# A change to a kernel

A Trainium2 kernel in raw Bass. Each change is traced through the code before it is run; then its result is given, and at the end why.

## The inputs

From the reference program:

~~~python
kernel_name = 'mk_sandwich_d2_jaxref_r4_6a3e81'
~~~

The reference program's inputs, by name, type and shape:

~~~text
L0_attn_x: float32 [8, 1024, 256]
L0_attn_Wq: float32 [256, 256]
L0_attn_bq: float32 [256]
L0_attn_Wk: float32 [256, 256]
L0_attn_bk: float32 [256]
L0_attn_Wv: float32 [256, 256]
L0_attn_bv: float32 [256]
L0_attn_Wo: float32 [256, 256]
L0_attn_bo: float32 [256]
L0_ffn_router_w: float32 [16, 256]
L0_ffn_correction_bias: float32 [16]
L0_ffn_gate_w: float32 [16, 256, 64]
L0_ffn_up_w: float32 [16, 256, 64]
L0_ffn_down_w: float32 [16, 64, 256]
L0_ffn_shared_gate_w: float32 [512, 256]
L0_ffn_shared_up_w: float32 [512, 256]
L0_ffn_shared_down_w: float32 [256, 512]
L1_attn_fw_in_w: float32 [1024, 256]
L1_attn_fw_conv_w: float32 [512, 1, 4]
L1_attn_fw_conv_b: float32 [512]
L1_attn_fw_xproj_w: float32 [48, 512]
L1_attn_fw_dt_w: float32 [512, 16]
L1_attn_fw_dt_b: float32 [512]
L1_attn_fw_Alog: float32 [512, 16]
L1_attn_fw_Dp: float32 [512]
L1_attn_fw_out_w: float32 [256, 512]
L1_attn_bw_in_w: float32 [1024, 256]
L1_attn_bw_conv_w: float32 [512, 1, 4]
L1_attn_bw_conv_b: float32 [512]
L1_attn_bw_xproj_w: float32 [48, 512]
L1_attn_bw_dt_w: float32 [512, 16]
L1_attn_bw_dt_b: float32 [512]
L1_attn_bw_Alog: float32 [512, 16]
L1_attn_bw_Dp: float32 [512]
L1_attn_bw_out_w: float32 [256, 512]
L1_attn_proj_w: float32 [256, 512]
L1_attn_proj_b: float32 [256]
L1_attn_ln_w: float32 [256]
L1_attn_ln_b: float32 [256]
L1_ffn_fast_b: float32 [16, 16]
L1_ffn_w_fc: float32 [1024, 256]
L1_ffn_w_proj: float32 [256, 1024]
L1_ffn_u: float32 [1024, 16]
L1_ffn_v: float32 [16, 256]
L1_ffn_gate: float32 []
~~~

## The kernel

This version passes the check below. Parts that the changes do not touch are left out, as marked.

~~~python
from contextlib import ExitStack
import concourse.bass as bass
import numpy as np
from concourse import mybir
F32 = mybir.dt.float32
BF16 = mybir.dt.bfloat16
ALU = mybir.AluOpType
ACT = mybir.ActivationFunctionType
AX = mybir.AxisListType
P = 128
NSEQ, T, C = 8, 1024, 256
KC = C // P
NT = T // P
CH = 512
NCH = T // CH
H, D = 16, 16
NE, HE = 16, 64
NG, PG = 4, 4
TOPK, TOPG = 4, 2
HS = 512
NJ = (NE * HE + HS) // P
DI, DS, DTR, TAPS = 512, 16, 16, 4
NDI = DI // P
MC = 256
# ... lines 25 to 28 left out
XR = XC[-1] + DS
HF, RANK = 1024, 16
NF = HF // P
EPS = 1e-5
PARTS = 3
# ... lines 34 to 37 left out
class Phase:
    def __init__(self, nc, names, also=()):
        self.nc, self.names, self.also = nc, names.split(), also
    def __enter__(self):
        self.stack = ExitStack()
        self.sems = [self.stack.enter_context(self.nc.semaphore(n)) for n in self.names]
# ... lines 44 to 50 left out
def build(nc, a, out):
    ctx = ExitStack()
    with ctx:
        def sb(name, shape, dt=F32):
            return ctx.enter_context(nc.sbuf_tensor(name, shape, dt))
        xt = sb("xt", [P, NT, C])
        PAD = TAPS - 1
        xnp = sb("xnp", [P, KC, T + 2 * PAD])
        xnT = xnp[:, :, PAD:PAD + T]
        ytok = sb("ytok", [P, NT, C])
# ... lines 61 to 85 left out
        mv = sb("mv", [P, NT, 2])
        rstd = sb("rstd", [P, NT])
        gatec = sb("gatec", [P, 1])
        KB = 256
        WORK = 139 * KB
        wk = sb("wk", [P, WORK])
        ps = ctx.enter_context(nc.psum_tensor("ps", [P, 8 * CH], F32))
        def area(at, *shape, dt=F32):
            n = int(np.prod(shape)) // (2 if dt == BF16 else 1)
            assert at + n <= WORK, (at, shape)
            v = wk[:, at:at + n]
            v = v if dt == F32 else v.bitcast(dt)
            names = "abcd"[:len(shape)]
            if len(shape) == 1:
                return v
            return v.rearrange("p (%s) -> p %s" % (" ".join(names), " ".join(names)),
                               **{k: s for k, s in zip(names, shape)})
        def bank(i, n=1):
            return ps[:, i * CH:(i + n) * CH]
# ... lines 105 to 112 left out
        AnT = area(32 * KB, KC, T)
        wqkT = area(131 * KB, KC, 2 * C)
        wvT = area(135 * KB, KC, C)
# ... lines 116 to 122 stand in the diff
        combT = area(84 * KB, T, dt=BF16)
        route = area(88 * KB, 11 * KB)
        RC, NB = 4, 4
# ... lines 126 to 130 left out
        sz = [area((24 + 4 * i) * KB, NDI, MC) for i in range(2)]
        at = 32 * KB
        hb = [area(at + NDI * MC * n, NDI, MC) for n in range(DS)]
# ... lines 134 to 144 stand in the diff
        at += 2 * MC
        Bb = [area(at + NB * MC * i, NB, MC) for i in range(2)]
        WfT = area(0, KC, HF)
        WpT = area(12 * KB, NF, C)
        r2 = [area(64 * KB, NF, CH), area(112 * KB, NF, CH)]
        rl = area(24 * KB, 2, CH)
        o_scr = nc.dram_tensor("o_scr", (H, T, D), F32, kind="Internal").ap()
        wf_scr = nc.dram_tensor("wf_scr", (P, KC, HF), F32, kind="Internal").ap()
        wp_scr = nc.dram_tensor("wp_scr", (P, NF, C), F32, kind="Internal").ap()
        brow_scr = nc.dram_tensor("brow_scr", (PARTS, 3 * C), BF16, kind="Internal").ap()
        sel_scr = nc.dram_tensor("sel_scr", (PARTS * NE, NE // 2, P), BF16, kind="Internal").ap()
        bc_scr = nc.dram_tensor("bc_scr", (2, 2 * DS, MC), F32, kind="Internal").ap()
# ... lines 157 to 181 left out
        with Phase(nc, "loaded spilt halved made parted scaled ternary bit_t bit_c low_mm low_ev comb_mm "
# ... lines 183 to 199 left out
            def _(sp):
                for dst, src in LOADS:
                    sp.dma_start(dst, src).then_inc(loaded, 16)
                for dst, name in ROWS:
                    src = a[name]
# ... lines 205 to 299 left out
            def _(pe):
# ... lines 301 to 304 left out
                for d in range(2):
                    if d:
                        pe.wait_ge(comb_ev, d)
                    for e in range(NDI):
                        for k in range(KC):
                            mm = nc.tensor.matmul(bank(4, 2)[:, e * C:(e + 1) * C], ow[:, d, k, e * P:(e + 1) * P],
# ... lines 311 to 314 left out
                for k in range(KC):
                    for j in range(NF):
                        mm = nc.tensor.transpose(ps[:, (k * NF + j) * P:(k * NF + j + 1) * P],
# ... lines 318 to 320 left out
                for j in range(NF):
                    for k in range(KC):
                        mm = nc.tensor.transpose(ps[:, (j * KC + k) * P:(j * KC + k + 1) * P],
# ... lines 324 to 332 left out
        CT = NT // NCH
        NCLOSE = 8
# ... lines 335 to 339 left out
        def ln_stats(dve, s, src, c, nth, made=None, before=None):
            stat, aggr = s[0:2]
            for i in chunk(c):
                if made:
                    dve.wait_ge(made, i + 1 if before is None else i % CT + before + 1)
                nc.vector.bn_stats(st[:, i, :], src[:, i, :]).then_inc(stat, 1)
            for i in range(CT):
                dve.wait_ge(stat, nth * CT + i + 1)
                nc.vector.bn_aggr(mv[:, c * CT + i, :], st[:, c * CT + i, :]).then_inc(aggr, 1)
        def ln_rstd(pool, s, c, nth):
            aggr, rs_done = s[1:3]
            rs = rstd[:, c * CT:(c + 1) * CT]
            pool.wait_ge(aggr, (nth + 1) * CT)
            nc.gpsimd.tensor_scalar(rs, mv[:, c * CT:(c + 1) * CT, 1], EPS, None, ALU.add).then_inc(rs_done, 1)
            pool.wait_ge(rs_done, 2 * nth + 1)
            nc.gpsimd.tensor_tensor(rs, rs, half[:, c * CT:(c + 1) * CT], ALU.pow).then_inc(rs_done, 1)
        def ln_apply(dve, s, src, c, nth, dst=ytok):
            aggr, rs_done, centred, applied = s[1:5]
            dve.wait_ge(aggr, (nth + 1) * CT)
            dve.wait_ge(rs_done, 2 * (nth + 1))
            for i in chunk(c):
                nc.vector.tensor_scalar(dst[:, i, :], src[:, i, :], mv[:, i, 0:1], rstd[:, i:i + 1],
                                        ALU.subtract, ALU.mult).then_inc(applied, 1)
# ... lines 363 to 375 left out
        def add_residual(pool, s, c, nth, x=xt):
            applied, added = s[4:6]
            for i in range(CT):
                pool.wait_ge(applied, nth * CT + i + 1)
                t = c * CT + i
                nc.gpsimd.tensor_tensor(xt[:, t, :], x[:, t, :], ytok[:, t, :], ALU.add).then_inc(added, 1)
        def xn_tensor(pe, s, c, nth, banks, src=ytok):
            applied, added, xn_t = s[4:7]
            for i in range(CT):
                if nth is not None:
                    pe.wait_ge(applied, nth * CT + i + 1)
                for k in range(KC):
                    mm = nc.tensor.transpose(bank(banks[k])[:, i * P:(i + 1) * P],
                                             src[:, c * CT + i, k * P:(k + 1) * P], ident[:])
            mm.then_inc(xn_t, 1)
        def xn_scalar(act, s, c, nxn, banks):
            xn_t, xn_ready = s[6:8]
            act.wait_ge(xn_t, nxn + 1)
            for k in range(KC):
                nc.scalar.copy(xnT[:, k, c * CH:(c + 1) * CH], bank(banks[k])).then_inc(xn_ready, 1)
# ... lines 396 to 418 left out
        with nc.Fori(0, NSEQ) as seq:
            with Phase(nc, "brow_in moe_in qk_mm v_mm q_ev v_ev qk_prod s_sum mx_made s_sub exp_done es_made "
# ... lines 421 to 460 left out
                def _(pe):
# ... lines 462 to 482 left out
                    for i in range(NT):
# ... lines 484 to 488 left out
                        for d in range(D):
                            mm = nc.tensor.matmul(bank(i % 2)[:, 0:H * H], ident[:], prodS[i % 2][:, d, :],
# ... lines 491 to 494 left out
                    def heads_t(i):
# ... lines 496 to 498 left out
                        for k in range(KC):
                            mm = nc.tensor.transpose(bank(i % 4)[:, k * P:(k + 1) * P], An[:, i, k * P:(k + 1) * P],
# ... lines 501 to 506 left out
                    for i in range(NT):
# ... lines 508 to 512 left out
                        for k in range(KC):
                            mm = nc.tensor.matmul(bank(6 + i % 2)[:, 0:C], AnT[:, k, i * P:(i + 1) * P], woT[:, k, :],
# ... lines 515 to 621 left out
                def _(pool):
# ... lines 623 to 629 left out
                    pool.wait_ge(x_out, 16 * NCH)
# ... lines 631 to 634 left out
            STEPS = [(c, j) for js in (range(NE // 2, NJ), range(NE // 2)) for c in range(NCH) for j in js]
            NSH = NCH * (NJ - NE // 2)
            LAG = 1
            LATE = 1
            UNITS = [(0, c) for c in range(NMC)] + [(1, c) for c in reversed(range(NMC))]
            NU = len(UNITS)
            POOL_STATES = list(range(DS))[POOLED]
            NG4 = DS // NB
            VEC = [m for m in range(DS * NU) if m < DS or m % DS not in POOL_STATES]
            NTH = {m: w for w, m in enumerate(VEC)}
            POOL_SUM = {7: 0, 9: 1, 11: 2}
            FINISH = 2
            def pooled(g):
                return max(g, 0) * NPOOL
            def weighed(g):
# ... lines 650 to 656 stand in the diff
            Z_ACT, XD_ACT, LG_ACT = {0: 0, 1: 1, 2: 2, 3: 3}, 4, {6: 0, 7: 1}
# ... lines 658 to 679 stand in the diff
            CONV = {10: 0, 11: 1, 12: 2, 13: 3}
            SOFT = {8: "abs", 9: "exp", 10: "ln", 11: "less"}
            SILU, SUM, INJ, DIRECT = 15, 10, 13, 1
            NPART = 2 * PARTS - 2
# ... lines 684 to 686 left out
            CLOSE_UNIT = NU - 2
            UP_FIRST, DOWN_FIRST = 2, 4
            FSTEPS = [(c, j) for c in (1, 0) for j in range(NF)]
            FTILES = [c * CT + t for c in (1, 0) for t in range(CT)]
            EXPERTS, MAMBA, BITLINEAR = (
# ... lines 692 to 698 stand in the diff
                sems = list(sems)
                es_ = [sems.pop(0) for _ in EXPERTS.split()]
                ecs = [sems.pop(0) for _ in range(NCLOSE)]
                ms_ = [sems.pop(0) for _ in MAMBA.split()]
                mcs = [sems.pop(0) for _ in range(NCLOSE)]
                fs_ = [sems.pop(0) for _ in BITLINEAR.split()]
                fcs = sems
                (wdn_in, lg_mm, lg_exp, rt, comb_t, comb_ev, g_mm, u_mm, c_mm, sil_done, h_made, hc_made, e_mm,
# ... lines 707 to 713 stand in the diff
                f_added = fcs[5]
                NS = NCH * NJ
                DOWN = {NS - 8: 0, NS - 7: 1, NS - 6: 2, NS - 5: 3}
# ... lines 717 to 760 left out
                def pre_slot(piece):
                    at = 5 if AT[piece] < NFIRST and AT[piece] % 2 == 0 else 6
                    return bank(at)[:, 0:{X: XW, LG: 2 * MC, OUT: MT * C}.get(piece[0], MC)]
                def slot_before(piece):
                    at = AT[piece]
# ... lines 766 to 824 left out
                def _(dve):
# ... lines 826 to 931 left out
                    def conv(g, e):
                        d, c = UNITS[g]
                        x0 = xi0(d)
                        dve.wait_ge(pre_mm, MADE[X, g, e] + 1)
                        x, o = pre_slot((X, g, e)), u_[g % 3][:, e, :]
                        V.tensor_scalar(o, x[:, x0:x0 + MC], convw[:, d, e, TAPS - 1:TAPS], convb[:, d, e:e + 1],
                                        ALU.mult, ALU.add).then_inc(conv_op, 1)
                        for j in range(1, TAPS):
                            nconv[0] += 1
                            dve.wait_ge(conv_op, nconv[0])
                            s = x0 - j if d == 0 else x0 + j
                            V.scalar_tensor_tensor(out=o, in0=x[:, s:s + MC],
                                                   scalar=convw[:, d, e, TAPS - 1 - j:TAPS - j], in1=o,
                                                   op0=ALU.mult, op1=ALU.add)\
                                .then_inc(conv_op if j < TAPS - 1 else conv_done, 1)
# ... lines 947 to 950 left out
                    def scan(m):
# ... lines 952 to 961 left out
                        V.tensor_tensor_scan(h, in_time(d, flat(decay(m))), h, 0.0,
                                             ALU.mult, ALU.add).then_inc(scanned, 1)
                    def weigh(m):
# ... lines 965 to 967 left out
                        if w >= RC:
                            dve.wait_ge(sig, w - RC + 1)
                        V.tensor_tensor(hc[w % RC], hb[m % DS], col(c_row()).broadcast_to([P, NDI, MC]), ALU.mult)\
                            .then_inc(cm, 1)
                    def finish(g):
                        d, z, y = UNITS[g][0], sz[g % 2], bank(0, 2).rearrange("p (e t) -> p e t", t=MC)
                        dve.wait_ge(sig, weighed(g))
                        if g:
                            dve.wait_ge(psig, pooled(g))
                        dve.wait_ge(silu_z, g + 1)
                        V.tensor_tensor(z, y, z, ALU.mult).then_inc(gated, 1)
                    def out_evac(g):
                        d, c = UNITS[g]
                        dve.wait_ge(out_mm, g + 1)
                        y = ytok[:, c * MT:(c + 1) * MT, :]
                        V.tensor_tensor(y, out_slot(g).rearrange("p (a c) -> p a c", c=C),
                                        col(pb[:]).broadcast_to([P, MT, C]) if d == 0 else y, ALU.add)\
                            .then_inc(out_ev, 1)
                    def close_step(c, name, nth, naff):
                        what, level = name[:-1], int(name[-1])
                        if what == "stats":
                            if level == 2:
                                dve.wait_ge(m_added, CT * (naff + 1))
                            ln_stats(dve, mcs, xt if level == 2 else ytok, c, nth + level)
                        elif level == 0:
                            ln_affine(dve, mcs, c, nth, naff)
                        else:
                            ln_apply(dve, mcs, xt if level == 2 else ytok, c, nth + level)
                    def square(s):
                        c, j = FSTEPS[s]
                        dve.wait_ge(relu_done, s + 1)
                        if s == 0:
# ... lines 1000 to 1019 stand in the diff
                        for n in range(DS):
                            m = g * DS + n
# ... lines 1022 to 1031 left out
                            if g + 2 < NU and n in CONV:
                                conv(g + 2, CONV[n])
                            if g + 1 < NU and n == SUM:
# ... lines 1035 to 1040 stand in the diff
                    finish(NU - 1)
                    for s in range(UP_FIRST):
                        square(s)
                    out_evac(NU - 1)
                    squares = iter(range(UP_FIRST, NF))
                    dve.wait_ge(out_ev, NU)
# ... lines 1047 to 1053 left out
                    for c, x_in in enumerate((x_in0, x_in1)):
                        dve.wait_ge(x_in, 16)
                        ln_stats(dve, fcs, xin, c, c)
                    dve.wait_ge(out_mm, NU)
# ... lines 1058 to 1065 left out
                def _(pe):
                    def down(i):
                        pe.wait_ge(hc_made, (i // CT + 1) * NE // 2)
                        if i == 0:
                            pe.wait_ge(wdn_in, 16)
                        else:
                            pe.wait_ge(e_ev, i)
                        t = i % CT * P
                        for j in range(NJ):
                            mm = nc.tensor.matmul(bank(7)[:, 0:C], hid[:, i // CT, j, t:t + P], wdn[:, j, :],
                                                  start=(j == 0), stop=(j == NJ - 1))
                        mm.then_inc(e_mm, 1)
                    def take_slot(piece):
                        p = slot_before(piece)
                        if p is None:
                            return
                        if p[0] == OUT:
# ... lines 1083 to 1099 stand in the diff
                        o = pre_slot(piece)
                        if kind in (X, Z):
                            row = (i if kind == X else NDI + i) * P
                            x0 = c * MC + (PAD if kind == Z or d else 0)
                            for k in range(KC):
                                mm = nc.tensor.matmul(o, inT[:, d, k, row:row + P],
                                                      xnp[:, k, x0:x0 + (XW if kind == X else MC)],
                                                      start=(k == 0), stop=(k == KC - 1))
                        elif kind == XD:
                            for e in range(NDI):
                                mm = nc.tensor.matmul(o[0:XR, :], xpT[:, d, e, :], u_[g % 3][:, e, :], start=(e == 0),
                                                      stop=(e == NDI - 1))
                        else:
                            for e in range(2):
                                mm = nc.tensor.matmul(o[:, e * MC:(e + 1) * MC],
                                                      dtT[:, d, (2 * i + e) * P:(2 * i + e + 1) * P],
                                                      xd[g % 2][0:DTR, :], start=True, stop=True)
                        mm.then_inc(pre_mm, 1)
                    def project(g, t, half):
                        d, c = UNITS[g]
                        if (t, half) == (0, 0):
                            pe.wait_ge(gated, g + 1)
                            if g < NU - 1:
                                take_slot((OUT, g, 0))
                        o = out_slot(g)[:, t * C:(t + 1) * C]
                        for e in (2 * half, 2 * half + 1):
                            mm = nc.tensor.matmul(o, sz[g % 2][:, e, t * P:(t + 1) * P], WcT[:, d, e, :],
                                                  start=(e == 0), stop=(d == 1 and e == NDI - 1))
                        if d == 0:
                            t0 = c * MC + t * P
                            mm = nc.tensor.matmul(o, xnT[:, half, t0:t0 + P], PxT[:, half, :], start=False,
                                                  stop=(half == 1))
                        if (t, half) == (MT - 1, 1):
# ... lines 1133 to 1144 stand in the diff
                            pe.wait_ge(c_part, NPART * (g + 1))
                        if w:
                            pe.wait_ge(cm, w)
                        nc.tensor.matmul(c_row(), sel3[:, n:n + 1].broadcast_to([XR, P]), xc[g % 2][0:XR, :],
                                         start=True, stop=True).then_inc(c_bc, 1)
                    def add_state(h, first, last):
                        for j in range(2):
                            mm = nc.tensor.matmul(bank(j), ident[:], h[:, 2 * j:2 * j + 2, :]
                                                  .rearrange("p e t -> p (e t)"), start=first, stop=last)
                        return mm
                    def state_sum(m):
                        g, n, w = m // DS, m % DS, NTH[m]
                        opens = w in (0, weighed(g - 1))
                        pe.wait_ge(cm, w + 1)
                        if opens and g:
                            pe.wait_ge(gated, g)
                        add_state(hc[w % RC], opens, n == DS - 1).then_inc(sig, 1)
                    def pooled_sum(g, i):
                        pe.wait_ge(pw, pooled(g - 1) + i + 1)
                        add_state(hb[POOL_STATES[i]], False, False).then_inc(psig, 1)
# ... lines 1165 to 1169 left out
                    for s in range(NS):
                        c, j = STEPS[s]
                        if s == LATE:
                            xn_tensor(pe, ecs, 1, 0, (5, 7))
                            pe.wait_ge(e_xn_ready, KC)
                            for i in range(NT):
                                for k in range(KC):
                                    mm = nc.tensor.matmul(bank(6)[:, i * NE:(i + 1) * NE],
                                                          xnT[:, k, i * P:(i + 1) * P], rwT[:, k, :],
                                                          start=(k == 0), stop=(k == KC - 1))
                            mm.then_inc(lg_mm, 1)
                        if s >= 2:
                            pe.wait_ge(sil_done, s - 1)
                        for k in range(KC):
                            mm = nc.tensor.matmul(bank(s % 2), wgT[:, k, j * P:(j + 1) * P],
                                                  xnT[:, k, c * CH:(c + 1) * CH], start=(k == 0), stop=(k == KC - 1))
                        mm.then_inc(g_mm, 1)
                        if s >= 2:
                            pe.wait_ge(h_made, s - 1)
                        for k in range(KC):
                            mm = nc.tensor.matmul(bank(2 + s % 2), wuT[:, k, j * P:(j + 1) * P],
                                                  xnT[:, k, c * CH:(c + 1) * CH], start=(k == 0), stop=(k == KC - 1))
                        mm.then_inc(u_mm, 1)
                        if s == NSH + LAG:
                            pe.wait_ge(rt, routed[0])
                            for i in range(NT):
                                mm = nc.tensor.transpose(bank(4, 2)[0:PARTS * NE, i * P:(i + 1) * P], comb32[:, i, :],
                                                         ident[:])
                            mm.then_inc(comb_t, 1)
                            pe.wait_ge(comb_ev, 1)
                        for nh in weighted(s):
# ... lines 1201 to 1203 left out
                            nc.tensor.matmul(bank(4 + nh % 2), sel[0:PARTS * NE, j, :],
                                             combT[0:PARTS * NE, c * CH:(c + 1) * CH], start=True, stop=True)\
                                .then_inc(c_mm, 1)
                        if s in DOWN:
                            down(DOWN[s])
# ... lines 1209 to 1223 stand in the diff
                            pe.wait_ge(bit_in, 16)
                            pe.wait_ge(scanned, DS * NU)
                            pe.wait_ge(xn_ev, len(XN_PE))
# ... lines 1227 to 1230 left out
                        for k in range(KC):
                            mm = nc.tensor.matmul(bank(4 + s % 2), WfT[:, k, j * P:(j + 1) * P],
                                                  xnT[:, k, c * CH:(c + 1) * CH], start=(k == 0), stop=(k == KC - 1))
                        mm.then_inc(h_mm, 1)
                    def bit_down(n):
                        i = FTILES[n]
                        pe.wait_ge(sq_done, NF * (n // CT + 1))
                        if n == 0:
                            pe.wait_ge(out_ev, NU)
# ... lines 1240 to 1242 left out
                        for j in range(NF):
                            mm = nc.tensor.matmul(bank(n % 2)[:, 0:C], r2[i // CT][:, j, i % CT * P:(i % CT + 1) * P],
                                                  WpT[:, j, :], start=(j == 0), stop=(j == NF - 1))
# ... lines 1246 to 1251 stand in the diff
                            if m in NTH:
                                if NTH[m] + 1 < len(VEC):
                                    weights(VEC[NTH[m] + 1])
# ... lines 1255 to 1257 left out
                            piece = pe_piece(g, n)
                            if g and n in OUT_PE:
                                project(g - 1, *OUT_PE[n])
                            elif piece:
                                pre(piece)
# ... lines 1263 to 1281 left out
                def _(act):
                    def experts_out(i):
                        act.wait_ge(e_mm, i + 1)
                        nc.scalar.copy(ytok[:, i, :], bank(7)[:, 0:C]).then_inc(e_ev, 1)
                    def pre(some):
                        for piece in some:
                            kind, g, i = piece
                            d, b, o = UNITS[g][0], g % 2, pre_slot(piece)
                            act.wait_ge(pre_mm, MADE[piece] + 1)
                            if kind == Z:
                                if i == 0 and g >= 2:
                                    act.wait_ge(out_mm, g - 1)
                                nc.scalar.copy(sz[b][:, i, :], o).then_inc(pre_ev, 1)
                            elif kind == XD:
                                if g >= 2:
                                    act.wait_ge(bc_out, 16 * (g - 1))
                                    act.wait_ge(c_part, NPART * (g - 1))
                                nc.scalar.copy(xd[b][0:XR, :], o[0:XR, :]).then_inc(pre_ev, 1)
                            else:
                                if i == 0 and g >= 2:
                                    act.wait_ge(dA_done, NDI * DS * (g - 1))
                                for e in (2 * i, 2 * i + 1):
                                    ev = nc.scalar.activation(dl[b][:, e, :], o[:, (e - 2 * i) * MC:(e - 2 * i + 1) * MC],
                                                              ACT.Identity, bias=dtb[:, d, e:e + 1])
                                ev.then_inc(pre_ev, 1)
                    def soft(g, what):
                        e = du[g % 2]
                        if what == "abs":
                            if g >= 2:
                                act.wait_ge(dbu, DS * (g - 1))
                            act.wait_ge(pre_ev, evacuated((LG, g, NDI // 2 - 1)))
                            nc.scalar.activation(e, dl[g % 2], ACT.Abs).then_inc(sp_e, 1)
                        elif what == "exp":
                            act.wait_ge(sp_e, 2 * g + 1)
                            nc.scalar.activation(e, e, ACT.Exp, scale=-1.0).then_inc(sp_e, 1)
                            act.wait_ge(sp_e, 2 * (g + 1))
                            if g:
                                act.wait_ge(sp_c, g)
                            nc.scalar.activation(tt, e, ACT.Copy, bias=1.0).then_inc(sp_1, 1)
                        elif what == "ln":
                            act.wait_ge(sp_1, g + 1)
                            if g:
                                act.wait_ge(sp_sum, g)
                            nc.scalar.activation(tl, tt, ACT.Ln).then_inc(sp_ln, 1)
                        else:
# ... lines 1327 to 1332 stand in the diff
                        nc.scalar.activation(u, u, ACT.Silu).then_inc(silu_u, 1)
                    def silu_gate(g):
                        act.wait_ge(pre_ev, evacuated((Z, g, NDI - 1)))
# ... lines 1336 to 1343 stand in the diff
                            if n in LG_ACT:
                                pre([(LG, g + 1, LG_ACT[n])])
                            if n in SOFT:
                                soft(g + 1, SOFT[n])
                            if n == INJ and (g + 1) % NMC:
                                act.wait_ge(inj_a, carries(g + 1) + 1)
                                x = inj[(g + 1) % 2]
                                nc.scalar.activation(x, x, ACT.Exp).then_inc(inj_e, 1)
                        elif n in XN_ACT:
                            k, pair = XN_ACT[n]
                            act.wait_ge(xn_mm, sorted(XN_ACT).index(n) + 1)
                            at = CH + pair * MC
                            nc.scalar.copy(xnT[:, k, at:at + MC], pre_slot((XN, k, pair))).then_inc(xn_ev, 1)
# ... lines 1357 to 1360 left out
                    for s in range(NS):
                        if s == LATE:
                            xn_scalar(act, ecs, 1, 0, (5, 7))
                            act.wait_ge(lg_mm, 1)
                            nc.scalar.activation(sg.rearrange("p a b -> p (a b)"), bank(6)[:, 0:W], ACT.Exp,
                                                 scale=-1.0).then_inc(lg_exp, 1)
# ... lines 1367 to 1370 left out
                        if s == NSH + LAG:
                            act.wait_ge(comb_t, 1)
                            nc.scalar.copy(combT[0:PARTS * NE, :], bank(4, 2)[0:PARTS * NE, :]).then_inc(comb_ev, 1)
# ... lines 1374 to 1393 stand in the diff
                            m = g * DS + n
                            if n == 0:
                                act.wait_ge(delta, g + 1)
                            if g % NMC == 0 and n < 2:
# ... lines 1398 to 1403 stand in the diff
                            ahead(g, n)
                    def relu(s):
                        act.wait_ge(h_mm, s + 1)
                        if s == 0:
                            act.wait_ge(out_mm, NU - 1)
# ... lines 1409 to 1411 left out
                    def bit_out(n):
                        act.wait_ge(f_mm, n + 1)
                        nc.scalar.copy(ytok[:, FTILES[n], :], bank(n % 2)[:, 0:C]).then_inc(f_ev, 1)
# ... lines 1415 to 1427 left out
                def _(pool):
# ... lines 1429 to 1450 left out
                    def carry_in(g, n):
# ... lines 1452 to 1456 left out
                        if n == 0 and g > 1:
                            pool.wait_ge(kept, carries(g))
                            h = kept_h
                        nc.gpsimd.tensor_tensor(x[:, some, :], x[:, some, :], h, ALU.mult).then_inc(inj_h, 1)
                        pool.wait_ge(inj_h, 2 * carries(g) + (1 if n == 0 else 2))
                    def weigh_pooled(g):
# ... lines 1463 to 1465 left out
                        if (g + 1) % NMC:
                            nc.gpsimd.tensor_copy(kept_h, hall[:, 0:DS // 2, :, last(d)]).then_inc(kept, 1)
                            pool.wait_ge(kept, carries(g + 1))
                        for i, n in enumerate(POOL_STATES):
                            nc.gpsimd.tensor_tensor(hb[n], hb[n], col(Bb[j % 2][:, i, :]).broadcast_to([P, NDI, MC]),
                                                    ALU.mult).then_inc(pw, 1)
                    def part_c(g):
                        x, parts = xd[g % 2], xc[g % 2]
                        pool.wait_ge(pre_ev, evacuated((XD, g, 0)))
                        if g >= 2:
                            pool.wait_ge(c_bc, weighed(g - 2))
                        nth = NPART * g
                        nc.gpsimd.tensor_copy(parts[0:XR, :], x[0:XR, :]).then_inc(c_part, 1)
                        for q in range(1, PARTS):
                            rows, left = slice(XC[q], XR), x if q == 1 else xr
                            pool.wait_ge(c_part, nth + 2 * q - 1)
                            if q < PARTS - 1:
                                nc.gpsimd.tensor_tensor(xr[rows, :], left[rows, :], parts[rows, :], ALU.subtract)\
                                    .then_inc(c_part, 1)
                                pool.wait_ge(c_part, nth + 2 * q)
                                nc.gpsimd.tensor_copy(parts[rows, :], xr[rows, :]).then_inc(c_part, 1)
                            else:
                                nc.gpsimd.tensor_tensor(parts[rows, :], left[rows, :], parts[rows, :], ALU.subtract)\
                                    .then_inc(c_part, 1)
                        pool.wait_ge(c_part, nth + NPART)
                    def close_step(c, name, nth, nadd):
                        if name == "add":
# ... lines 1493 to 1508 stand in the diff
                        pool.wait_ge(du_done, g + 1)
                        for n in range(DS):
# ... lines 1511 to 1515 left out
                            if m - DS in NTH:
                                pool.wait_ge(cm, NTH[m - DS] + 1)
                            elif g:
                                pool.wait_ge(psig, pooled(g - 2) + POOL_STATES.index(n) + 1)
                            nc.gpsimd.tensor_tensor(hb[n], du[g % 2], col(Bb[j % 2][:, n % NB, :])
                                                    .broadcast_to([P, NDI, MC]), ALU.mult).then_inc(dbu, 1)
                            if g % NMC and n % NB == NB - 1:
                                pool.wait_ge(dbu, m + 1)
# ... lines 1524 to 1529 stand in the diff
                            weigh_pooled(g)
                        if g == CLOSE_UNIT:
                            close_step(1, "rstd0", 0, 0)
                        if g + 1 < NU:
                            part_c(g + 1)
                            for what in ("lost", "delta", "du"):
                                softplus(g + 1, what)
# ... lines 1537 to 1540 left out
                    for c in range(NCH):
                        ln_rstd(pool, fcs, c, c)
                    for n, c in enumerate((1, 0)):
                        ln_rstd(pool, fcs, c, 2 + n)
                        add_residual(pool, fcs, c, 2 + n)
        nc.sync.wait_ge(x_out, 16 * NCH)
# ... lines 1547 to 1568 left out
        "wdn": tiles(np.concatenate([g["L0_ffn_down_w"].reshape(NE * HE, C), g["L0_ffn_shared_down_w"].T])),
# ... lines 1570 to 1591 left out
~~~

## The check

Each version is built for the chip and then run in the instruction-level simulator with its race detector on. The run must end, and the outputs must be finite and agree with the reference within bounds. A version can fail by a data race, a semaphore race, a deadlock, NaN or inf, wrong values, a read of memory that it has not written, or a refusal by the build. The simulator fills memory that was never written with NaN and refuses most reads of bytes that still belong to an earlier tile.

## Change 1, to the kernel above

~~~diff
--- before.py
+++ after.py
@@ -116,7 +116,7 @@
         woT = area(137 * KB, KC, C)
         wgT = area(0, KC, NJ * P)
         wuT = area(12 * KB, KC, NJ * P)
-        wdn = area(104 * KB, NJ, C)
+        wdn = area(101 * KB, NJ, C)
         sel = area(99 * KB, NE // 2, P, dt=BF16)
         hid = area(32 * KB, NCH, NJ, CH)
         sil = area(80 * KB, 2, CH)
@@ -134,11 +134,13 @@
         hall = area(at, DS, NDI, MC)
         at += DS * NDI * MC
         hc = [area(at + NDI * MC * i, NDI, MC) for i in range(RC)]
-        inj = [area(at + NDI * MC * RC + i * DS * NDI, DS, NDI) for i in range(2)]
-        at += NDI * MC * RC + 2 * DS * NDI
+        at = 113 * KB
+        inj = [area(at + i * DS * NDI, DS, NDI) for i in range(2)]
+        at += 2 * DS * NDI
         xc = [area(at + i * MC // 2, MC, dt=BF16) for i in range(2)]
         xr = area(at + MC, MC)
         kept_h = area(at + 2 * MC, DS // 2, NDI)
+        shift = area(at + 2 * MC + DS // 2 * NDI, NT // NCH)
         tt, tl = [area((120 + 4 * i) * KB, NDI, MC) for i in range(2)]
         at = 128 * KB
         xd = [area(at + MC * i, MC) for i in range(2)]
@@ -650,7 +652,7 @@
                 return DS * (g + 1) - pooled(g)
             def batches(g):
                 return NG4 * (g + 1) + max(g, 0)
-            X, Z, XD, LG, OUT, XN = "x", "z", "xd", "lg", "out", "xn"
+            X, Z, XD, LG, OUT, XN, XE = "x", "z", "xd", "lg", "out", "xn", "xe"
             AHEAD = {X: 2, XD: 1, LG: 1, Z: 1}
             PRE_PE = {0: (XD, 0), 2: (LG, 0), 3: (LG, 1), 8: (X, 0), 9: (X, 1), 10: (X, 2),
                       11: (X, 3), 12: (Z, 0), 13: (Z, 1), 14: (Z, 2), 15: (Z, 3)}
@@ -658,22 +660,25 @@
             OUT_PE, OUT_DVE = {4: (0, 0), 5: (0, 1), 6: (1, 0), 7: (1, 1)}, 9
             XN_PE = {8: (0, 0), 9: (0, 1), 10: (1, 0), 11: (1, 1)}
             XN_ACT = {12: (0, 0), 13: (0, 1), 14: (1, 0), 15: (1, 1)}
+            XE_PE = {4: (0, 0), 5: (1, 0), 6: (0, 1), 7: (1, 1)}
+            XE_ACT = {8: (0, 0), 9: (1, 0), 10: (0, 1), 11: (1, 1)}
             def pe_piece(g, n):
                 if g and n == min(OUT_PE):
                     return OUT, g - 1, 0
                 if g == NU - 1 and n in XN_PE:
                     return (XN,) + XN_PE[n]
+                if g == 0 and n in XE_PE:
+                    return (XE,) + XE_PE[n]
                 if n in PRE_PE:
                     kind, i = PRE_PE[n]
                     if g + AHEAD[kind] < NU:
                         return kind, g + AHEAD[kind], i
                 return None
-            FIRST = (((X, 0, 0), (X, 0, 1)), ((X, 0, 2), (X, 0, 3)), ((X, 1, 0), (X, 1, 1)), ((X, 1, 2), (X, 1, 3)),
-                     ((XD, 0, 0),), ((Z, 0, 0), (Z, 0, 1)), ((LG, 0, 0),), ((LG, 0, 1),),
-                     ((Z, 0, 2), (Z, 0, 3)))
-            FLAT = [p for slot in FIRST for p in slot]
-            NFIRST = len(FLAT)
-            SLOT = FLAT + [pe_piece(g, n) for g in range(NU) for n in range(DS) if pe_piece(g, n)]
+            FIRST = [(X, 0, e) for e in range(NDI)] + [(XD, 0, 0), (LG, 0, 0), (LG, 0, 1)] + \
+                [(X, 1, e) for e in range(NDI)]
+            GATE = [(Z, 0, e) for e in range(NDI)]
+            NFIRST = len(FIRST)
+            SLOT = FIRST + GATE + [pe_piece(g, n) for g in range(NU) for n in range(DS) if pe_piece(g, n)]
             AT = {p: m for m, p in enumerate(SLOT)}
             MADE = {p: m for m, p in enumerate([p for p in SLOT if p[0] in (X, Z, XD, LG)])}
             PLACE = {p: m for m, p in enumerate([p for p in SLOT if p[0] in (Z, XD, LG)])}
@@ -692,7 +697,7 @@
                 "wdn_in lg_mm lg_exp rt comb_t comb_ev g_mm u_mm c_mm sil_done h_made hc_made e_mm e_ev",
                 "bit_in pre_mm pre_ev conv_op conv_done silu_u silu_z bc_out bc_b0 bc_b1 sp_e "
                 "sp_1 sp_ln sp_t sp_c sp_s sp_r sp_sum delta du_done dA_done dbu scanned inj_a inj_e inj_h injected zeroed c_bc "
-                "cm sig gated out_mm out_ev xn_mm xn_ev c_part kept pw psig",
+                "cm sig gated out_mm out_ev xn_mm xn_ev xe_mm xe_ev xe_nb c_part kept pw psig",
                 "x_in0 x_in1 wt_in h_mm relu_done sq_done f_mm f_ev",
             )
             with Phase(nc, " ".join((EXPERTS, closing("e_"), MAMBA, closing("m_"), BITLINEAR, closing("f_")))) as (block, sems):
@@ -707,7 +712,7 @@
                  e_ev) = es_
                 (bit_in, pre_mm, pre_ev, conv_op, conv_done, silu_u, silu_z, bc_out, bc_b0, bc_b1, sp_e,
                  sp_1, sp_ln, sp_t, sp_c, sp_s, sp_r, sp_sum, delta, du_done, dA_done, dbu, scanned, inj_a, inj_e, inj_h, injected, zeroed, c_bc,
-                 cm, sig, gated, out_mm, out_ev, xn_mm, xn_ev, c_part, kept, pw, psig) = ms_
+                 cm, sig, gated, out_mm, out_ev, xn_mm, xn_ev, xe_mm, xe_ev, xe_nb, c_part, kept, pw, psig) = ms_
                 (x_in0, x_in1, wt_in, h_mm, relu_done, sq_done, f_mm, f_ev) = fs_
                 e_added, e_xn_ready = ecs[5], ecs[7]
                 m_added, m_xn_ready = mcs[5], mcs[7]
@@ -1000,20 +1005,17 @@
                             dve.wait_ge(du_done, NU)
                         nc.vector.tensor_tensor(r2[c][:, j, :], rl[:, s % 2, :], bank(4 + s % 2), ALU.mult)\
                             .then_inc(sq_done, 1)
-                    for g in range(2):
-                        for e in range(NDI):
-                            conv(g, e)
-                    ln_stats(dve, ecs, ytok, 1, 3, e_ev)
-                    ln_apply(dve, ecs, ytok, 1, 3)
-                    dve.wait_ge(e_added, NT)
-                    ln_stats(dve, ecs, xt, 1, 4)
-                    ln_apply(dve, ecs, xt, 1, 4)
+                    for e in range(NDI):
+                        conv(0, e)
                     softplus(0)
-                    dve.wait_ge(e_xn_ready, 3 * KC)
-                    dve.wait_ge(pre_ev, len([p for p in FLAT if p in PLACE]))
+                    for e in range(NDI):
+                        conv(1, e)
+                    dve.wait_ge(pre_ev, len([p for p in FIRST if p in PLACE]))
+                    dve.wait_ge(conv_done, 2 * NDI)
                     for i in range(2):
                         V.memset(decay(i)[:, :, first(0):first(0) + 1], 0.0).then_inc(zeroed, 1)
                     dve.wait_ge(zeroed, 2)
+                    ln_stats(dve, ecs, ytok, 1, 3, e_ev)
                     for g in range(NU):
                         d, c = UNITS[g]
                         turn = g + 1 < NU and UNITS[g + 1][0] != d
@@ -1035,6 +1037,9 @@
                                 softplus(g + 1)
                             if m == CLOSE_UNIT * DS + min(CLOSE_DVE):
                                 dve.wait_ge(out_ev, g)
+                            if m == 1:
+                                dve.wait_ge(e_added, NT)
+                                ln_stats(dve, ecs, xt, 1, 4)
                             for name in CLOSE_DVE.get(m - CLOSE_UNIT * DS, ()):
                                 close_step(1, name, 0, 0)
                     weigh(DS * NU - 1)
@@ -1083,17 +1088,21 @@
                             pe.wait_ge(out_ev, p[1] + 1)
                         elif p[0] == XN:
                             pe.wait_ge(xn_ev, AT[p] - AT[(XN,) + XN_PE[min(XN_PE)]] + 1)
+                        elif p[0] == XE:
+                            pe.wait_ge(xe_ev, AT[p] - AT[(XE,) + XE_PE[min(XE_PE)]] + 1)
                         elif p[0] == X:
                             pe.wait_ge(conv_done, p[1] * NDI + p[2] + 1)
                         else:
                             pe.wait_ge(pre_ev, evacuated(p))
                     def pre(piece):
                         kind, g, i = piece
-                        if kind == XN:
+                        if kind in (XN, XE):
                             return ahead_t(piece)
                         d, c = UNITS[g]
                         if kind == XD:
                             pe.wait_ge(silu_u, g + 1)
+                        if kind == X and i == 0 and g in (2, 3):
+                            pe.wait_ge(xe_ev, KC * (g - 1))
                         if kind == LG and i == 0:
                             pe.wait_ge(pre_ev, evacuated((XD, g, 0)))
                         take_slot(piece)
@@ -1133,12 +1142,15 @@
                             mm.then_inc(out_mm, 1)
                     def ahead_t(piece):
                         kind, k, pair = piece
-                        pe.wait_ge(mcs[4], 3 * CT)
+                        if kind == XN:
+                            pe.wait_ge(mcs[4], 3 * CT)
+                        else:
+                            pe.wait_ge(ecs[4], 5 * CT)
                         take_slot(piece)
                         for j in range(MT):
                             mm = nc.tensor.transpose(pre_slot(piece)[:, j * P:(j + 1) * P],
                                                      ytok[:, CT + pair * MT + j, k * P:(k + 1) * P], ident[:])
-                        mm.then_inc(xn_mm, 1)
+                        mm.then_inc(xn_mm if kind == XN else xe_mm, 1)
                     def weights(m):
                         g, n, w = m // DS, m % DS, NTH[m]
                         if w in (0, weighed(g - 1)):
@@ -1209,15 +1221,18 @@
                     pe.wait_ge(hc_made, NS - NSH)
                     xn_tensor(pe, ecs, 0, 2, (5, 6))
                     pe.wait_ge(e_xn_ready, 2 * KC)
-                    for n, slot in enumerate(FIRST):
-                        for piece in slot:
+                    for piece in FIRST[0:NDI]:
+                        pre(piece)
+                    down(CT)
+                    for piece in FIRST[NDI:NDI + 3]:
+                        pre(piece)
+                    for n in range(2):
+                        down(CT + 1 + n)
+                        for piece in FIRST[NDI + 3 + 2 * n:NDI + 5 + 2 * n]:
                             pre(piece)
-                        if n < CT:
-                            down(CT + n)
+                    down(NT - 1)
                     pe.wait_ge(sil_done, NS)
                     pe.wait_ge(h_made, NS)
-                    xn_tensor(pe, ecs, 1, 4, (0, 2))
-                    pe.wait_ge(e_xn_ready, 3 * KC)
                     def up(s):
                         c, j = FSTEPS[s]
                         if s == 0:
@@ -1246,6 +1261,8 @@
                         mm.then_inc(f_mm, 1)
                     pe.wait_ge(e_ev, NT)
                     weights(0)
+                    for piece in GATE:
+                        pre(piece)
                     for g in range(NU):
                         for n in range(DS):
                             m = g * DS + n
@@ -1327,6 +1344,12 @@
                             act.wait_ge(sp_ln, g + 1)
                             nc.scalar.activation(tt, tt, ACT.Copy, bias=-1.0).then_inc(sp_t, 1)
                             nc.scalar.activation(dl[g % 2], dl[g % 2], ACT.Relu).then_inc(sp_r, 1)
+                    def apply_close(src, c, nth):
+                        act.wait_ge(xe_nb, 2 * (nth - 2))
+                        for i in range(CT):
+                            t = c * CT + i
+                            nc.scalar.activation(ytok[:, t, :], src[:, t, :], ACT.Identity, bias=shift[:, i:i + 1],
+                                                 scale=rstd[:, t:t + 1]).then_inc(ecs[3], 1)
                     def silu_conv(g):
                         act.wait_ge(conv_done, NDI * (g + 1))
                         u = u_[g % 3]
@@ -1336,8 +1359,13 @@
                         z = sz[g % 2]
                         nc.scalar.activation(z, z, ACT.Silu).then_inc(silu_z, 1)
                     def ahead(g, n):
-                        if g and n in Z_ACT:
+                        if n in Z_ACT:
                             pre([(Z, g, Z_ACT[n])])
+                        if g == 0 and n in XE_ACT:
+                            k, pair = XE_ACT[n]
+                            act.wait_ge(xe_mm, sorted(XE_ACT).index(n) + 1)
+                            at = CH + pair * MC
+                            nc.scalar.copy(xnT[:, k, at:at + MC], pre_slot((XE, k, pair))).then_inc(xe_ev, 1)
                         if g + 1 < NU:
                             if n == XD_ACT:
                                 pre([(XD, g + 1, 0)])
@@ -1374,20 +1402,17 @@
                         if s in DOWN:
                             experts_out(DOWN[s])
                     xn_scalar(act, ecs, 0, 1, (5, 6))
-                    for n, slot in enumerate(FIRST):
-                        if n == 2:
-                            silu_conv(0)
-                        if n == CT:
-                            silu_conv(1)
-                        pre([p for p in slot if p[0] != X])
-                        if n == len(FIRST) - 2:
-                            for what in ("abs", "exp"):
-                                soft(0, what)
-                        if n < CT:
-                            experts_out(CT + n)
+                    silu_conv(0)
+                    experts_out(CT)
+                    pre(FIRST[NDI:NDI + 3])
+                    for what in ("abs", "exp"):
+                        soft(0, what)
+                    experts_out(CT + 1)
                     for what in ("ln", "less"):
                         soft(0, what)
-                    xn_scalar(act, ecs, 1, 2, (0, 2))
+                    experts_out(CT + 2)
+                    silu_conv(1)
+                    experts_out(CT + 3)
                     for g in range(NU):
                         d, c = UNITS[g]
                         for n in range(DS):
@@ -1398,6 +1423,10 @@
                                 act.wait_ge(zeroed, 2 * (g // NMC) + n + 1)
                             if m >= 2:
                                 act.wait_ge(scanned, m - 1)
+                            if m == 0:
+                                apply_close(ytok, 1, 3)
+                            if m == 4:
+                                apply_close(xt, 1, 4)
                             for e in range(NDI):
                                 nc.scalar.activation(decay(m)[:, e, rest(d)], dl[g % 2][:, e, rest(d)], ACT.Exp,
                                                      scale=Aneg[:, d, e, n:n + 1]).then_inc(dA_done, 1)
@@ -1493,16 +1522,23 @@
                             add_residual(pool, mcs, c, nth + 1)
                         else:
                             ln_rstd(pool, mcs, c, nth + int(name[-1]))
+                    def ln_shift(c, nth):
+                        rs = rstd[:, c * CT:(c + 1) * CT]
+                        pool.wait_ge(ecs[2], 2 * (nth + 1))
+                        if nth > 3:
+                            pool.wait_ge(ecs[3], nth * CT)
+                        nc.gpsimd.tensor_tensor(shift, mv[:, c * CT:(c + 1) * CT, 0], rs, ALU.mult).then_inc(xe_nb, 1)
+                        pool.wait_ge(xe_nb, 2 * (nth - 3) + 1)
+                        nc.gpsimd.tensor_scalar(shift, shift, -1.0, None, ALU.mult).then_inc(xe_nb, 1)
                     ln_rstd(pool, ecs, 1, 0)
                     ln_rstd(pool, ecs, 0, 1)
                     add_residual(pool, ecs, 0, 1)
                     ln_rstd(pool, ecs, 0, 2)
-                    ln_rstd(pool, ecs, 1, 3)
-                    add_residual(pool, ecs, 1, 3)
-                    ln_rstd(pool, ecs, 1, 4)
                     part_c(0)
                     for what in ("lost", "delta", "du"):
                         softplus(0, what)
+                    ln_rstd(pool, ecs, 1, 3)
+                    ln_shift(1, 3)
                     pool.wait_ge(e_ev, NT)
                     for g in range(NU):
                         d = UNITS[g][0]
@@ -1524,6 +1560,11 @@
                                 some = slice(n + 1 - NB, n + 1)
                                 x = hall[:, some, :, first(d)]
                                 nc.gpsimd.tensor_tensor(x, x, inj[g % 2][:, some, :], ALU.add).then_inc(injected, 1)
+                            if m == 1:
+                                add_residual(pool, ecs, 1, 3)
+                            if m == 2:
+                                ln_rstd(pool, ecs, 1, 4)
+                                ln_shift(1, 4)
                             if m - CLOSE_UNIT * DS in CLOSE_POOL:
                                 close_step(1, CLOSE_POOL[m - CLOSE_UNIT * DS], 0, 0)
                         if g:
~~~

### Trace

1. Hunks in order.
- `wdn` moves from 104 KB to 101 KB.
- `inj`, `xc`, `xr`, `kept_h` are re-based at 113 KB, and a new `shift` of 4 floats follows.
- New piece kind `XE` with `XE_PE` and `XE_ACT`. `FIRST` becomes a flat list of 11, and `GATE` holds four Z pieces.
- Semaphores `xe_mm`, `xe_ev`, `xe_nb` are added to the name string and the unpacking.
- DVE: conv(0), softplus(0), conv(1), a new `conv_done` wait, stats 3 before the loop, stats 4 at m=1. Both `ln_apply(dve, ecs, ..., 1, 3/4)` calls go.
- PE: `take_slot`, `pre` and `ahead_t` learn XE. The opening order of pieces and downs changes, `xn_tensor(pe, ecs, 1, 4, (0, 2))` goes, and GATE follows `weights(0)`.
- ACT: new `apply_close`, Z for g=0 and XE copies in `ahead`, reordered opening, calls at m=0 and m=4.
- Pool: new `ln_shift`, with the residual and second rstd moved to m=1 and m=2.

2. Space. `wdn` is NJ*C = 12*256 = 3072 floats, 12 KB, so it now spans 101..113. `sel` spans 99..101 (8*128 bf16 = 512 floats). `inj` starts at 113 KB with 2*64 floats, `xc` takes 256, `xr` 256, `kept_h` 32 and `shift` 4, which ends at 113 KB + 676 floats, below 116 KB. The line filling `xc` is now reached before the last downs read `wdn`; the move separates the two. `hc` spans 96..112 if `hall` starts at 32 KB, and its first write follows a `dbu` made after `pool.wait_ge(e_ev, NT)`, so `wdn` is dead by then. `r2[1]` at 112..128 is written only in the late bitlinear part. No overlap is found here.

3. Slots. Are bank parities still right? FIRST has 4+3+4 = 11 pieces: X(0,0) bank 5, X(0,1) bank 6, XD index 4 bank 5, LG0 index 5 bank 6, LG1 index 6 bank 5, X(1,3) index 10 bank 5. GATE begins at index 11, in bank 6, as does everything after. The body of `slot_before` is partly left out. The memset of the decay buffers now follows `dve.wait_ge(conv_done, 2 * NDI)` = 8 and the three pre_ev counts, so every FIRST piece has been consumed by then.

4. Opening order, run for a cycle. PE makes X(0,0..3), each slot released by conv_done 1, 2. ACT `silu_conv(0)` needs conv_done 4, which DVE gives. PE `down(4)`, then XD after silu_u 1, LG0 after pre_ev 1, LG1. ACT does `experts_out(4)`, then XD, LG0, LG1, abs, exp. PE `down(5)` needs e_ev 5, given. ACT `experts_out(5)`, then ln and less; DVE softplus(0) can proceed and conv(1) follows. X(1,0) and X(1,1) are made after down(5), X(1,2) after down(6) and conv_done 5. ACT reaches `experts_out(6)`, then silu_conv(1) at conv_done 8, then experts_out(7). PE `down(7)` needs e_ev 7. No cycle shows in printed lines; the softplus bodies are left out.

5. pre_ev order. PLACE has XD, LG0, LG1, then Z(0,0..3), then XD(1), LG(1). ACT emits FIRST[4:7], then Z at n=0..3 of g=0, XD at 4, LG at 6 and 7. The orders agree. XE is outside MADE and PLACE, and uses `xe_mm` and `xe_ev`, so pre_mm stays in step.

6. Stats 3 into the first apply. DVE `ln_stats(dve, ecs, ytok, 1, 3, e_ev)` waits e_ev 5..8 and raises aggr to 16. Pool `ln_rstd(pool, ecs, 1, 3)` waits aggr 16 and raises rs_done to 8. `ln_shift(1, 3)` waits ecs[2] at 8, writes `shift`, waits xe_nb 1 and negates it, giving xe_nb 2. ACT `apply_close(ytok, 1, 3)` waits xe_nb 2*(3-2) = 2. The operands are a [P,1] bias and a [P,1] scale, which the Trainium skill's ScalarE page allows as per-partition pointer operands. The value is x*rstd - mean*rstd, the same as before. `shift` is written before it is read.

7. What does that apply announce? It ends `.then_inc(ecs[3], 1)`. Indices of the closing semaphores come from the unpackings: `aggr, rs_done, centred, applied = s[1:5]` gives s[1] aggr, s[2] rs_done, s[3] centred, s[4] applied; `applied, added = s[4:6]` agrees. So the ACT work raises `centred`, while the removed `ln_apply` raised `applied`.

8. Who still waits on `applied`? Pool at m=1 calls `add_residual(pool, ecs, 1, 3)`, whose loop runs `pool.wait_ge(applied, nth * CT + i + 1)`: ecs[4] at 13, 14, 15, 16. PE in `ahead_t` for XE waits `ecs[4]` at 5*CT = 20.

9. Can anything else lift ecs[4] above 12? Stages 0, 1 and 2 of `ecs` account for three groups of CT = 4. Some of those DVE lines are left out, but the earlier version's waits for 13..16 stood for the work of the removed `ln_apply(..., 1, 3)`; had the left-out lines supplied those counts already, the residual would have read ytok unordered with that apply. The hunks that add increments touch ecs[3], xe_nb, xe_mm and xe_ev only. ecs[4] therefore stays at 12.

10. Follow the stop. Pool issues its m=0 and m=1 work and halts at ecs[4] >= 13. `e_added` never reaches NT = 8, so DVE halts at m=1 on `dve.wait_ge(e_added, NT)`. PE at g=0, n=4 halts on ecs[4] >= 20. ACT soon halts at `scanned`, or at m=4 in `apply_close` on xe_nb 4, which Pool never reaches. No engine can move another.

11. A second count of the same kind: `ln_shift(1, 4)` waits `ecs[3]` at nth*CT = 16. With `centred` raised only by `apply_close`, it holds 4 then. Whether `ln_affine` raises it in `ecs` is left out, but step 10 stops Pool earlier.

12. Remaining places. `take_slot` for XE waits xe_ev 1.. by position, and X(2,0) waits xe_ev 2, X(3,0) xe_ev 4, both reachable only after XE. ACT copies XE in the sorted order 8..11, matching PE's 4..7. `rstd` and `mv` rewrites for stage 4 follow `e_added`, which follows the first apply by design.

13. Weighing. No earlier race, illegal operand or unwritten read was found on the way to m=1 of the loop. The wait for ecs[4] at 13 has no remaining increment on any schedule, since the new apply raises ecs[3]. The forecast is a hang in the first sequence, with Pool, DVE and PE all held behind that count.

Verdict before the run: it deadlocks (chance of passing: 4 in 100).

### Result

The version deadlocked.

~~~text
DeadlockException: Deadlock detected!
simulate(): machine quiescent with 55 timeline(s) still parked — deadlock:
  core 0 I-1187: parked on SemWait { wait: SyncWait { sync_type: semaphore, id: 207, ant_name: Some("dbu"), wait_mode: sem_ge_imm, wait_value: Some(4), wait_reg: None }, receive_overhead_ns: 0 }
  core 0 I-1728: parked on SemWait { wait: SyncWait { sync_type: semaphore, id: 183, ant_name: Some("e_added"), wait_mode: sem_ge_imm, wait_value: Some(8), wait_reg: None }, receive_overhead_ns: 7 }
  core 0 I-3445: parked on SemWait { wait: SyncWait { sync_type: semaphore, id: 215, ant_name: Some("cm"), wait_mode: sem_ge_imm, wait_value: Some(2), wait_reg: None }, receive_overhead_ns: 29 }
[cut]
~~~

## Trying a fix

Steps 7 to 10 found it: Pool cannot pass ecs[4] >= 13, so e_added misses 8 and dbu misses 4. The cm wait for 2 fits PE in weights at m=1, before step 10's n=4. Step 11's ecs[3] wait for 16 is the same slip.

~~~diff
--- before.py
+++ after.py
@@ -1350,5 +1350,5 @@
                             t = c * CT + i
                             nc.scalar.activation(ytok[:, t, :], src[:, t, :], ACT.Identity, bias=shift[:, i:i + 1],
-                                                 scale=rstd[:, t:t + 1]).then_inc(ecs[3], 1)
+                                                 scale=rstd[:, t:t + 1]).then_inc(ecs[4], 1)
                     def silu_conv(g):
                         act.wait_ge(conv_done, NDI * (g + 1))
@@ -1527,5 +1527,5 @@
                         pool.wait_ge(ecs[2], 2 * (nth + 1))
                         if nth > 3:
-                            pool.wait_ge(ecs[3], nth * CT)
+                            pool.wait_ge(ecs[4], nth * CT)
                         nc.gpsimd.tensor_tensor(shift, mv[:, c * CT:(c + 1) * CT, 0], rs, ALU.mult).then_inc(xe_nb, 1)
                         pool.wait_ge(xe_nb, 2 * (nth - 3) + 1)
~~~

The first apply now raises ecs[4] from 12 to 16, which serves the residual and ln_shift(1, 4). The second raises it to 20 for the XE transposes. Traced through g=0, the XE slots at n=4 to 7 drain at ACT's n=8 to 11 without a cycle. The risk is a fault hidden behind the hang: slot order, or the moved areas against left-out lines. Chance of passing: 77 in 100.

The patched version passed the check.

The run confirms that both edits together let the check finish; the patched version was not run on a chip. They cure the fault and give up no part of the change. The second edit was not tested alone, and its wait for 16 repeats what Pool's residual already awaited. The try's link from Pool's stop to `dbu` 4 is a likely reading, since the printed lines do not show that waiter. The forecast's trace of g=0 partly rests on left-out lines. No further place to mend shows.

## Why change 1 failed

A wait needs an increment on the very semaphore that it names, and a tuple unpacking decides which one that is. Before the change, `ln_apply` took `applied` from `s[1:5]` and `add_residual` took it from `s[4:6]`, and both give `s[4]`; `apply_close` writes the index by hand and names `ecs[3]`. The Trainium skill's page on debugging hangs lists unsatisfiable semaphore waits as a cause, so a chip would hang too (not run).

The trace in hindsight. The trace's verdict was right. Steps 7 to 9 decided it: the index read, then the count of 12 against 13.

Step 10 errs in "PE at g=0, n=4 halts on ecs[4] >= 20": at m=1 PE calls `weights(2)`, which waits for a `cm` count that DVE, stopped at m=1, does not reach. Its alternative for ACT, "at m=4 in `apply_close` on xe_nb 4", cannot be reached either: m=4 first waits for `scanned` 3.

Step 9 inferred the count of the left-out DVE lines. Step 4 left the softplus bodies open, and the parked loop wait of DVE shows that its opening finished. Step 11's fault on `ecs[3]` stays unproved as a hang of its own: the body of `ln_affine` is left out, the failing run stopped Pool earlier, and the patched version waits on `ecs[4]` instead.

To carry over. When a step moves to another engine, resolve the semaphore index its new lines raise through the unpacking, and check that every wait the removed step used to satisfy still gets its count.
